# A change to a kernel

A Trainium2 kernel in raw Bass. Each change is traced through the code before it is run; then its result is given, and at the end why.

## The kernel

This version passes the check below. Parts that the changes do not touch are left out, as marked.

~~~python
from contextlib import ExitStack
import concourse.bass as bass
from concourse import mybir
F32 = mybir.dt.float32
F32R = mybir.dt.float32r
BF16 = mybir.dt.bfloat16
ALU = mybir.AluOpType
ACT = mybir.ActivationFunctionType
AX = mybir.AxisListType
P = 128
EPS = 1e-5
MASKED = -1e30
NEVER = -3e38
class Tally:
    def __init__(self, sem):
        self.sem, self.base, self.n = sem, 0, 0
    @property
    def at(self):
        return self.base + self.n
    def mark(self, ins):
        ins.then_inc(self.sem, 1)
        self.n += 1
    def restart(self, base):
        self.base, self.n = base, 0
def early_fusion_kernel(nc, x, txt, tok_W, tok_b, tok_pos, tok_cls, ln_w, W_qk, W_o, wte,
                        gate_w, gate_b, bias, Wu, bu, Wg, bg, Wd, bd, sWu, sbu, sWg, sbg, sWd, sbd, out):
    B, C, HI, WI = x.shape
    NTXT, E = txt.shape[1:]
    PS = 16
    G = HI // PS
    NIMG = 1 + G * G
    S = NIMG + NTXT
    TAIL = S - P
    NH = W_qk.shape[0]
    EB = E - P
    V = wte.shape[0]
    NE = Wu.shape[0]
    HID = Wu.shape[2]
    PAIRS = B // 2
    GRP = 4
    UPB = NH // GRP
    UPP = 2 * UPB
    SP = P + 64
    CW = 2 * S
    TT = 2 * TAIL
# ... lines 46 to 58 stand in the diff
    ROUTE = 2.5
    NW = NE + 1
    with ExitStack() as ctx:
        def sb(name, shape, dt=F32):
            return ctx.enter_context(nc.sbuf_tensor(name, shape, dt))
        def sem(name):
            return ctx.enter_context(nc.semaphore(name))
        bank = [ctx.enter_context(nc.psum_tensor(f"bank{n}", [P, 512], F32)) for n in range(8)]
        ident = sb("ident", [P, P])
        identb = sb("identb", [P, P], BF16)
        cmask = sb("cmask", [P, P], BF16)
        tmask = sb("tmask", [P, 64], BF16)
        mhalf = sb("mhalf", [P, 4])
# ... lines 72 to 88 stand in the diff
                n *= d
# ... lines 90 to 98 stand in the diff
        lnw = sb("lnw", [P, E])
        gwa = sb("gwa", [P, NE])
        gwb = sb("gwb", [64, NE])
# ... lines 102 to 109 stand in the diff
        z = sb("z", [P, 2, 2, E])
        st = sb("st", [P, 4, 6])
# ... lines 112 to 116 left out
        xa = sb("xa", [P, 2, SP])
        xb = sb("xb", [P, 2, SP])
        qa = part_of(area_a, 0, P, 2, 3, NH, 64)
        qb = part_of(area_b, 0, P, 2, 3, NH, 64)
# ... lines 121 to 123 left out
        pm = sb("pm", [P, 2, GRP, P])
        pt = sb("pt", [P, 2, 2, S])
# ... lines 126 to 132 stand in the diff
        fa = part_of(area_a, 0, P, PAIRS, CW)
        fb = part_of(area_a, PAIRS * CW, P, PAIRS, CW)
        xf = hin[:].rearrange("p b c e -> p (b c e)").rearrange("p (i t e) -> p i t e", i=PAIRS, t=3)
# ... lines 136 to 144 left out
        PAD = 8
# ... lines 146 to 151 stand in the diff
        wrb = sb("wrb", [P, 2, 2, HID])
        wdn = sb("wdn", [P, 2, E])
# ... lines 154 to 160 stand in the diff
        xbh = sb("xbh", [P, PAIRS, CW], F32R)
        xbl = sb("xbl", [P, PAIRS, CW], F32R)
        wah = sb("wah", [P, 2, 2, HID], F32R)
        wal = sb("wal", [P, 2, 2, HID], F32R)
# ... lines 165 to 186 stand in the diff
        s_w2 = sem("s_w2")
# ... lines 188 to 193 left out
        xnT_ready = sem("xnT_ready")
        qa_ready = sem("qa_ready")
        qb_ready = sem("qb_ready")
# ... lines 197 to 209 left out
        ot_act = sem("ot_act")
# ... lines 211 to 217 stand in the diff
        avg_psum = sem("avg_psum")
        avg_ready = sem("avg_ready")
        c_psum = sem("c_psum")
# ... lines 221 to 233 left out
        bias_added = sem("bias_added")
# ... lines 235 to 245 left out
        out_done = sem("out_done")
        dve_own = sem("dve_own")
        pool_own = sem("pool_own")
# ... lines 249 to 273 stand in the diff
            sp.dma_start(gwa[:], gate_w[0:P, :]).then_inc(s_small2, 16)
            sp.dma_start(gwb[:], gate_w[P:E, :]).then_inc(s_small2, 16)
            sp.dma_start(gbb[:], gate_b.rearrange("(a e) -> a e", a=1).broadcast_to([P, NE])).then_inc(s_small2, 16)
# ... lines 277 to 285 stand in the diff
                    sp.dma_start(wrb[0:64, slot, c, :], w[P:E, :]).then_inc(w_in[slot], 16)
                    sp.dma_start(wrb[64:P, slot, c, :], w[P:E, :]).then_inc(w_in[slot], 16)
            def load_down(slot, dn, b1, b2):
                sp.dma_start(wdn[:, slot, :], dn).then_inc(wd_in[slot], 16)
                sp.dma_start(bcol[:, slot, 0:1], b1).then_inc(wd_in[slot], 16)
                sp.dma_start(bcol[:, slot, 1:2], b2).then_inc(wd_in[slot], 16)
# ... lines 292 to 297 left out
            def split_done(k):
                sp.wait_ge(wal_ready, k + 1)
                sp.wait_ge(wbs_ready, k + 1)
# ... lines 301 to 306 left out
            with sp.Fori(0, (NE - 2) // 2) as j:
                sp.wait_ge(down_done, 16 * j + 8)
# ... lines 309 to 311 left out
                sp.wait_ge(down_done, 16 * j + 16)
# ... lines 313 to 315 left out
            sp.wait_ge(down_done, 8 * (NE - 1))
# ... lines 317 to 326 stand in the diff
            wte_v = wte[0:P * WROWS, :].rearrange("(p c r) e -> c p r e", p=P, r=WR)
            own.mark(pool.memset(ident[:], 0.0))
            own.mark(pool.memset(cmask[:], 0.0))
            own.mark(pool.memset(tmask[:], 0.0))
# ... lines 331 to 333 left out
            pool.wait_ge(pool_own, own.at)
            own.mark(pool.affine_select(out=ident[:], in_=ident[:], compare_op=ALU.not_equal, fill=1.0,
                                        base=0, pattern=[[-1, P]], channel_multiplier=1))
            own.mark(pool.affine_select(out=cmask[:], in_=cmask[:], compare_op=ALU.is_ge, fill=MASKED,
                                        base=0, pattern=[[-1, P]], channel_multiplier=1))
# ... lines 339 to 344 stand in the diff
            own.mark(pool.affine_select(out=upper[:], in_=upper[:], compare_op=ALU.is_gt, fill=1.0,
                                        base=64, pattern=[[0, 1]], channel_multiplier=-1))
            own.mark(pool.affine_select(out=sign[:], in_=sign[:], compare_op=ALU.is_gt, fill=-1.0,
                                        base=64, pattern=[[0, 1]], channel_multiplier=-1))
            own.mark(pool.memset(mhalf[:], -0.5))
# ... lines 350 to 407 stand in the diff
                pool.wait_ge(xfT_dve, 2 * i + 2)
                pool.tensor_tensor(xbl[:, i], fb[:, i], xbh[:, i].bitcast(F32), ALU.subtract).then_inc(x_low, 1)
            for i in range(PAIRS - 1):
                rstd(3, PAIRS + i + 1)
# ... lines 412 to 422 left out
            with pool.Fori(0, NE // 2 - 1) as j:
                w_low(0, 2 * j + 2)
                w_low(1, 2 * j + 3)
# ... lines 426 to 454 stand in the diff
                act.activation(xb[0:64, b, :], bank[7][0:64, SP:2 * SP], ACT.Copy).then_inc(xnT_ready, 1)
# ... lines 456 to 467 left out
            def prob_out(u, U):
                act.wait_ge(turned_main, U + 1)
                at = 0 if u < UPB else TAIL
                act.activation(pT0[:, :, at:at + P], bank[2][:, :].rearrange("p (j t) -> p j t", j=GRP),
                               ACT.Copy).then_inc(probT_main, 1)
            def mix_out(u, U):
                g, b = u % UPB, u // UPB
# ... lines 475 to 496 stand in the diff
                    exps(u + 1, U + u + 1)
                    if u >= 1:
                        mix_out(u - 1, U + u - 1)
# ... lines 500 to 505 stand in the diff
                prob_out(5, U + 5)
# ... lines 507 to 512 stand in the diff
            act.wait_ge(avg_psum, 1)
            def features_act(i):
                act.wait_ge(xfT_psum, i + 1)
                act.activation(fa[:, i, :], bank[i % 2][:, 0:CW], ACT.Copy).then_inc(xfT_act, 1)
                act.activation(xah[:, i, :], bank[i % 2][:, 0:CW], ACT.Copy).then_inc(xfT_act, 1)
# ... lines 518 to 527 left out
            act.activation(wah[:, 0], wra[:, 0], ACT.Copy).then_inc(wh_ready, 1)
            act.activation(wbt[:], wrb[:, 0], ACT.Copy, scale=sign[:, 0:1]).then_inc(wh_ready, 1)
# ... lines 530 to 535 left out
            def w_high(slot, loads):
                act.wait_ge(w_in[slot], 16 * WLOADS * loads)
                act.activation(wah[:, slot], wra[:, slot], ACT.Copy).then_inc(wh_ready, 1)
                act.activation(wbt[:], wrb[:, slot], ACT.Copy, scale=sign[:, 0:1]).then_inc(wh_ready, 1)
# ... lines 540 to 557 left out
            for q in range(NT // 4):
# ... lines 559 to 608 stand in the diff
                    pe.wait_ge(xnT_ready, 2 * bt)
                pe.transpose(bank[7][:, 0:P], z[:, b, 0, 0:P], ident[:])
                pe.transpose(bank[7][:, P:SP], z[0:64, b, 1, 0:P], ident[0:64, 0:64])
                pe.transpose(bank[7][0:64, SP:SP + P], z[:, b, 0, P:E], ident[:])
                pe.transpose(bank[7][0:64, SP + P:2 * SP], z[0:64, b, 1, P:E], ident[0:64, 0:64]).then_inc(xnT_psum, 1)
            def scores(u, U):
                g, b = u % UPB, u // UPB
                h = GRP * g
                main = bank[0][:, :].rearrange("p (j t) -> p j t", j=GRP)
# ... lines 618 to 696 left out
            def project(U, between=()):
                pe.wait_ge(ot_act, U + UPP)
                pe.wait_ge(ot_dve, 2 * (U + UPB))
# ... lines 700 to 710 left out
            turn_in(1, 1, 0)
# ... lines 712 to 732 stand in the diff
                for u in range(UPP - 1):
                    queries_in(2 * i + (u + 1) // UPB, (u + 1) % UPB)
                    scores(u + 1, U + u + 1)
                    if u >= 1:
# ... lines 737 to 748 stand in the diff
                if not last:
# ... lines 750 to 752 left out
                if last:
                    pe.wait_ge(s_small2, 96)
# ... lines 755 to 761 stand in the diff
            def products(dst, c, i, k):
                o = dst[:, 0:CW]
# ... lines 764 to 838 left out
        def _(dve):
            own = Tally(dve_own)
# ... lines 841 to 879 stand in the diff
            dve.scalar_tensor_tensor(out=w2a[:], in0=w2a[:], scalar=SCALE, in1=w2a[:], op0=ALU.mult,
                                     op1=ALU.mult).then_inc(s_w2, 1)
# ... lines 882 to 891 stand in the diff
                    own.mark(dve.bn_stats(st[0:src.shape[0], t, :], src))
                dve.wait_ge(dve_own, own.at)
# ... lines 894 to 896 left out
                dve.wait_ge(dve_own, own.at)
                dve.tensor_scalar(ve[:, 0:n], mv[:, 0:n, 1], add, None, ALU.add).then_inc(var_ready, 1)
            def norm_begin(h):
                stats_begin([h[:, 0, 0, :], h[:, 0, 1, :], h[:, 1, 0, :], h[:, 1, 1, :]], EPS * EPS / (1.0 + EPS))
            def norm_end(i, h):
                dve.wait_ge(rstd_ready, i + 1)
                for b in range(2):
# ... lines 904 to 906 left out
                    dve.wait_ge(dve_own, own.at)
                    dve.tensor_tensor(z[:, b], z[:, b], lnw[:].rearrange("p (a e) -> p a e", a=1)
                                      .broadcast_to([P, 2, E]), ALU.mult).then_inc(z_ready, 1)
# ... lines 910 to 912 left out
            def queries(b, bt, groups=range(UPB)):
                dve.wait_ge(xnT_ready, 2 * bt + 2)
                for h in range(GRP * groups[0], GRP * (groups[-1] + 1)):
                    last = dve.tensor_scalar(qa[:, b, :, h, :], xa[:, b, :].rearrange("p (c t) -> p c t", c=3),
                                             w2a[:, h:h + 1], None, ALU.mult)
                    if h % GRP == GRP - 1:
                        last.then_inc(qa_ready, 1)
# ... lines 920 to 938 left out
            def tails_out(u, U):
                at = P if u < UPB else 0
# ... lines 941 to 953 left out
            def residual(i):
                for t in range(3):
                    dve.wait_ge(wo_done, 2 * i + (1 if t < 2 else 2))
                    n, m = COLS[t][1], t // 2
                    src = bank[4][:, t * E:(t + 1) * E] if t < 2 else bank[5][0:n, 0:E]
# ... lines 959 to 988 left out
            def w_stack(slot, k):
                dve.wait_ge(wh_ready, 2 * k + 2)
                dve.scalar_tensor_tensor(out=wbs[:, slot], in0=wrb[:, slot], scalar=upper[:, 0:1],
                                         in1=wbt[:].bitcast(F32), op0=ALU.mult, op1=ALU.add).then_inc(wbs_ready, 1)
            def fuse(n, st_):
# ... lines 994 to 998 left out
                dve.scalar_tensor_tensor(out=hidT[:, sl, 0:CW], in0=bank[2 + sl][:, 0:CW],
                                         scalar=bcol[:, (n // PAIRS) % 2, 1:2], in1=sil[:, sl, :], op0=ALU.add,
                                         op1=ALU.mult).then_inc(hid_ready, 1)
            def features_out(i):
# ... lines 1003 to 1017 stand in the diff
                    divide(u, U + u)
                    maxima(u + 1, U + u + 1)
                    if u >= 1:
# ... lines 1021 to 1037 stand in the diff
                        if u == 3:
                            keep(0, i + 1)
                            queries(0, 2 * i + 2, [0])
                        if u == 4:
                            queries(0, 2 * i + 2, [1, 2])
                divide(5, U + 5)
# ... lines 1044 to 1049 stand in the diff
                mix_out(5, U + 5)
                if not last:
# ... lines 1052 to 1084 left out
            def rows(v, n):
# ... lines 1086 to 1098 left out
            def first_four(v, n):
# ... lines 1100 to 1108 left out
                side, step = 0, 1
                while step < n:
                    link(dve.tensor_tensor(scan[:, 1 - side, :, PAD:PAD + n], scan[:, side, :, PAD:PAD + n],
                                           scan[:, side, :, PAD - step:PAD - step + n], ALU.add))
                    side, step = 1 - side, 2 * step
# ... lines 1114 to 1132 left out
            def gather(n, st_, e):
                sl, i = n % 2, n % PAIRS
                for t in range(3):
# ... lines 1136 to 1138 left out
                    src = bank[4 + sl][:, t * E:(t + 1) * E] if t < 2 else bank[6 + sl][0:TT, 0:E]
# ... lines 1140 to 1206 left out
~~~

## The check

Each version is built for the chip and then run in the instruction-level simulator with its race detector on. The run must end, and the outputs must be finite and agree with the reference within bounds. A version can fail by a data race, a semaphore race, a deadlock, NaN or inf, wrong values, a read of memory that it has not written, or a refusal by the build. The simulator fills memory that was never written with NaN and refuses most reads of bytes that still belong to an earlier tile. The race detector takes semaphore waits and drains, with what follows from them, as order. Queue order serves between TensorE's matmuls and transposes, except in the row-tile case below; on another engine it does not order a compute instruction's write after an earlier compute instruction's read, whatever the distance. It also counts as data races, when nothing orders them, two engines on one PSUM bank and 32-partition quadrant, reads included; two matmuls from different row tiles of one tiling mode into one bank and quadrant; and two Pool instructions in which different Q7 cores both read or both write the same 16 partitions, the cores being counted from each operand's start partition. A wait on an engine's compute instruction covers its earlier compute instructions. Most reads of SBUF or PSUM bytes last written under another tensor's name are refused, padding included.

## Change 1, to the kernel above

~~~diff
--- before.py
+++ after.py
@@ -46,13 +46,15 @@
     COLS = [(0, P), (CW - P, P), (P, TT)]
     NCH = NH * E // P
     SCALE = float(E) ** -0.5
-    KC = C * PS * PS // P
-    BG = B * G
+    IMG = HI * WI // PS
+    HALF = PS // 2
+    PATCH = C * PS
     WROWS = V // P
-    WR = 49
+    WR = 14
+    NCHUNK = WROWS // WR
     WREST = V - P * WROWS
-    assert TAIL <= 64 and EB == 64 and HID == P and WROWS == WR * B and NH == GRP * UPB
-    assert PAIRS == 4
+    assert TAIL <= 64 and EB == 64 and HID == P and WROWS == WR * NCHUNK and NH == GRP * UPB
+    assert PAIRS == 4 and PATCH == 48 and G * G <= 64
     NT = 3 * PAIRS
     TG = NE // 2
     TOPK = 4
@@ -72,17 +74,18 @@
         vmean = sb("vmean", [P, 1])
         nregi = sb("nregi", [P, 2], mybir.dt.int32)
         nregf = sb("nregf", [P, 2])
-        firsthalf = sb("firsthalf", [P, 1])
+        shift = sb("shift", [P, 2])
         nreg = sb("nreg", [P, 2])
         nnreg = sb("nnreg", [P, 2])
         upper = sb("upper", [P, 1])
         sign = sb("sign", [P, 1])
-        wtok = sb("wtok", [P, KC, E])
+        wtok = sb("wtok", [2 * PATCH, HALF, E])
         tokb = sb("tokb", [P, 2])
         posr = sb("posr", [P, 2, 4 * G * G])
-        posx = sb("posx", [P, 2, G, B, G])
+        posx = sb("posx", [P, 2, P])
+        postab = sb("postab", [P, E])
         area_a = sb("area_a", [P, 2 * NH * SP])
-        area_b = sb("area_b", [P, C * PS * WI])
+        area_b = sb("area_b", [P, 2 * NH * SP])
         def part_of(area, at, *shape):
             n = 1
             for d in shape[1:]:
@@ -90,9 +93,8 @@
             names = "abcd"[:len(shape) - 1]
             dims = {c: d for c, d in zip(names, shape[1:])}
             return area[0:shape[0], at:at + n].rearrange(f"p ({' '.join(names)}) -> p {' '.join(names)}", **dims)
-        wo_raw = part_of(area_a, 0, P, 2, NCH, P)
-        xpat = part_of(area_b, 0, BG, C, G, PS * PS)
         woT = sb("woT", [P, NCH, E])
+        wo_low = sb("wo_low", [64, NCH, P])
         wqk = sb("wqk", [NH, E])
         w2a = sb("w2a", [P, NH])
         w2b = sb("w2b", [64, NH])
@@ -102,8 +104,6 @@
         gbb = sb("gbb", [P, NE])
         rbias = sb("rbias", [P, NE])
         bdx = sb("bdx", [NW, E])
-        patT = sb("patT", [P, 2, KC, BG])
-        emb = sb("emb", [BG, G, E])
         hin = sb("hin", [P, B, 2, E])
         htail = sb("htail", [P, PAIRS, E])
         R = sb("R", [P, NT, E])
@@ -126,7 +126,10 @@
         pT0 = sb("pT0", [P, GRP, S])
         pT1 = sb("pT1", [P, GRP, TAIL])
         oT = sb("oT", [P, NCH, CW])
-        ximg = oT[0:BG].rearrange("p c t -> p (c t)")[:, 0:C * PS * WI].rearrange("p (c w) -> p c w", c=C)
+        xflat = oT[0:2 * PATCH].rearrange("p c t -> p (c t)")[:, 0:B * IMG]
+        ximg = xflat.rearrange("p (b s) -> p b s", b=B)
+        wo_raw = [R[:].rearrange("p t e -> p (t e)").rearrange("p (c k) -> p c k", c=NCH), wo_low]
+        wbar = sb("wbar", [P, 3, E])
         wrest = sb("wrest", [P, E])
         avg = sb("avg", [P, 2])
         cbc = sb("cbc", [P, E])
@@ -146,6 +149,7 @@
         scan = sb("scan", [P, 2, NT, PAD + NE])
         wts = sb("wts", [P, NT, NW])
         wT = part_of(area_b, 0, NW, NT, P)
+        emb_bank = [bank[n] for n in (6, 5, 3, 2)]
         wT_bank = [bank[n] for n in (0, 2, 1)]
         bias_bank = [bank[n] for n in (3, 0, 2, 1, 4, 6)]
         wra = sb("wra", [P, 2, 2, HID])
@@ -154,7 +158,7 @@
         bcol = sb("bcol", [P, 2, 2])
         sil = part_of(area_b, NT * P, P, 2, CW)
         hidT = sb("hidT", [P, 2, CW])
-        with nc.sbuf_tensor("wacc", [P, WR, E], F32) as wacc:
+        with nc.sbuf_tensor("wacc", [P, 2, WR, E], F32) as wacc:
             pass
         xah = sb("xah", [P, PAIRS, CW], F32R)
         xal = sb("xal", [P, PAIRS, CW], F32R)
@@ -165,22 +169,19 @@
         wbs = sb("wbs", [P, 2, 2, HID], F32R)
         wbt = sb("wbt", [P, 2, HID], F32R)
         s_const = sem("s_const")
-        s_x = sem("s_x")
+        s_x = [sem(f"s_x{i}") for i in range(PAIRS)]
+        s_shift = sem("s_shift")
         s_tokw = sem("s_tokw")
-        s_xpat = sem("s_xpat")
         s_pos = sem("s_pos")
         s_wo = sem("s_wo")
         s_small = sem("s_small")
         s_small2 = sem("s_small2")
-        s_text = sem("s_text")
-        s_emb = [sem("s_emb_first"), sem("s_emb_rest")]
+        s_text = [sem("s_text_first"), sem("s_text_rest")]
         s_zero = sem("s_zero")
         s_posx = sem("s_posx")
         s_posps = sem("s_posps")
-        s_patps = sem("s_patps")
-        s_patT = sem("s_patT")
         s_embps = sem("s_embps")
-        s_embsb = sem("s_embsb")
+        s_hin = sem("s_hin")
         s_wops = sem("s_wops")
         s_woT = sem("s_woT")
         s_wqps = sem("s_wqps")
@@ -211,7 +212,8 @@
         ot_dve = sem("ot_dve")
         wo_done = sem("wo_done")
         proj_read = sem("proj_read")
-        wte_in = sem("wte_in")
+        wte_in = [sem("wte_in_even"), sem("wte_in_odd")]
+        wbar_ready = sem("wbar_ready")
         wte_rest = sem("wte_rest")
         wsum_ready = sem("wsum_ready")
         wte_fold = sem("wte_fold")
@@ -249,25 +251,33 @@
         WLOADS = 6
         DLOADS = 3
         block = ctx.enter_context(nc.Block())
+        def image_in(queue, b):
+            for c in range(C):
+                at = (0, PS, 4 * PS)[c]
+                queue.dma_start(ximg[at:at + PS, b].rearrange("p (g w) -> p g w", g=G),
+                                x[b, c].rearrange("(g p) w -> p g w", p=PS)).then_inc(s_x[b // 2], 16)
+            queue.dma_start(ximg[5 * PS:6 * PS, b].rearrange("p (g w) -> p g w", g=G)[:, :, 0:WI - HALF],
+                            x[b, C - 1].rearrange("(g p) w -> p g w", p=PS)[:, :, HALF:WI]).then_inc(s_x[b // 2], 16)
         @block.sync
         def _(sp):
-            sp.dma_start(tokb[:, 0:1], tok_b[0:P].rearrange("(e a) -> e a", a=1)).then_inc(s_pos, 16)
-            sp.dma_start(tokb[0:64, 1:2], tok_b[P:E].rearrange("(e a) -> e a", a=1)).then_inc(s_pos, 16)
-            for b in range(B // 2):
-                sp.dma_start(ximg[b * G:(b + 1) * G, :, :],
-                             x[b].rearrange("c (g p) w -> g c (p w)", p=PS)).then_inc(s_x, 16)
-            sp.dma_start(wtok[:], tok_W.rearrange("(k p) e -> p k e", p=P)).then_inc(s_tokw, 16)
-            sp.wait_ge(s_zero, 2)
             TM = P - NIMG
-            for b in range(B):
-                sp.dma_start(hin[0:1, b, 0, :], tok_cls[0]).then_inc(s_text, 16)
-                sp.dma_start(hin[NIMG:P, b, 0, :], txt[b, 0:TM, :]).then_inc(s_text, 16)
-                sp.dma_start(hin[0:TAIL, b, 1, :], txt[b, TM:NTXT, :]).then_inc(s_text, 16)
-                sp.dma_start(htail[TAIL * (b % 2):TAIL * (b % 2) + TAIL, b // 2, :], txt[b, TM:NTXT, :]).then_inc(s_text, 16)
-            sp.wait_ge(s_x, 16 * B)
+            def text_in(n, b0, b1):
+                sp.dma_start(hin[NIMG:P, b0:b1, 0, :], txt[b0:b1, 0:TM, :].rearrange("b t e -> t b e")).then_inc(s_text[n], 16)
+                sp.dma_start(hin[0:TAIL, b0:b1, 1, :], txt[b0:b1, TM:NTXT, :].rearrange("b t e -> t b e")).then_inc(s_text[n], 16)
+            image_in(sp, 0)
+            sp.wait_ge(s_zero, 1)
+            text_in(0, 0, 2)
+            sp.dma_start(hin[NIMG - 1:NIMG, :, 0, :], tok_cls[0].rearrange("a (c e) -> a c e", c=1)
+                         .broadcast_to([1, B, E])).then_inc(s_text[0], 16)
+            for b in range(2, B, 2):
+                image_in(sp, b)
+            text_in(1, 2, B)
+            tails = txt[:, TM:NTXT, :].rearrange("(i k) t e -> k t i e", k=2)
+            for k in range(2):
+                sp.dma_start(htail[TAIL * k:TAIL * k + TAIL, :, :], tails[k]).then_inc(s_text[1], 16)
             for part, rows in ((0, P), (1, 64)):
                 src = W_o[P * part:P * part + rows, :].rearrange("o (q j e) -> o q j e", q=NH // 2, j=2)
-                dst = wo_raw[0:rows, part].rearrange("o (q c) e -> o q c e", c=3)
+                dst = wo_raw[part][0:rows].rearrange("o (q c) e -> o q c e", c=3)
                 for j in range(2):
                     sp.dma_start(dst[:, :, j, :], src[:, :, j, 0:P]).then_inc(s_wo, 16)
                     sp.dma_start(dst[:, :, 2, 64 * j:64 * j + 64], src[:, :, j, P:E]).then_inc(s_wo, 16)
@@ -277,9 +287,6 @@
             sp.dma_start(rbias[:], bias.rearrange("(a e) -> a e", a=1).broadcast_to([P, NE])).then_inc(s_small2, 16)
             sp.dma_start(bdx[0:NE, :], bd).then_inc(s_small2, 16)
             sp.dma_start(bdx[NE:NW, :], sbd.rearrange("(a e) -> a e", a=1)).then_inc(s_small2, 16)
-            sp.wait_ge(s_embsb, G)
-            for b in range(B):
-                sp.dma_start(hin[1:NIMG, b, 0, :], emb[b * G:(b + 1) * G, :, :]).then_inc(s_emb[min(b // 2, 1)], 16)
             def load_in(slot, up, gt):
                 for c, w in enumerate((up, gt)):
                     sp.dma_start(wra[:, slot, c, :], w[0:P, :]).then_inc(w_in[slot], 16)
@@ -317,10 +324,10 @@
             routed_down(0, NE - 1)
             for i in range(PAIRS):
                 sp.wait_ge(bias_added, (3 * i + 2) // 2 + 1)
-                for k in range(2):
-                    sp.dma_start(out[2 * i + k, 0:P, :], R[:, 3 * i + k, :]).then_inc(out_done, 16)
-                    sp.dma_start(out[2 * i + k, P:S, :], R[TAIL * k:TAIL * k + TAIL, 3 * i + 2, :]).then_inc(out_done, 16)
-            sp.wait_ge(out_done, 16 * 4 * PAIRS)
+                both, main = slice(2 * i, 2 * i + 2), slice(3 * i, 3 * i + 2)
+                sp.dma_start(out[both, 1:NIMG, :].rearrange("b t e -> t b e"), R[0:NIMG - 1, main, :]).then_inc(out_done, 16)
+                sp.dma_start(out[both, NIMG:P, :].rearrange("b t e -> t b e"), R[NIMG:P, main, :]).then_inc(out_done, 16)
+            sp.wait_ge(out_done, 16 * 5 * PAIRS)
         @block.gpsimd
         def _(pool):
             own = Tally(pool_own)
@@ -339,6 +346,11 @@
             own.mark(pool.affine_select(out=tmask[0:64, :], in_=tmask[0:64, :], compare_op=ALU.is_ge, fill=MASKED,
                                         base=0, pattern=[[-1, 64]], channel_multiplier=1))
             pool.wait_ge(pool_own, own.at)
+            own.mark(pool.affine_select(out=cmask[:], in_=cmask[:], compare_op=ALU.not_equal, fill=MASKED,
+                                        base=-(NIMG - 1), pattern=[[0, P]], channel_multiplier=1))
+            pool.wait_ge(pool_own, own.at)
+            own.mark(pool.memset(cmask[:, NIMG - 1:NIMG], 0.0))
+            pool.wait_ge(pool_own, own.at)
             own.mark(pool.affine_select(out=tmask[64:P, :], in_=tmask[64:P, :], compare_op=ALU.is_ge, fill=MASKED,
                                         base=0, pattern=[[-1, 64]], channel_multiplier=1))
             pool.wait_ge(pool_own, own.at)
@@ -350,58 +362,51 @@
             own.mark(pool.memset(vmean[:], 1.0 / V))
             own.mark(pool.iota(nregi[:, 0:1], pattern=[[0, 1]], base=1, channel_multiplier=1))
             own.mark(pool.iota(nregi[:, 1:2], pattern=[[0, 1]], base=P + 1 - TAIL, channel_multiplier=1))
-            own.mark(pool.memset(firsthalf[:], 0.0))
+            own.mark(pool.memset(shift[:], 0.0))
             pool.wait_ge(pool_own, own.at)
-            own.mark(pool.affine_select(out=firsthalf[:], in_=firsthalf[:], compare_op=ALU.is_ge, fill=float(TAIL),
+            own.mark(pool.affine_select(out=shift[:, 0:1], in_=shift[:, 0:1], compare_op=ALU.is_ge, fill=1.0,
+                                        base=-(NIMG - 1), pattern=[[0, 1]], channel_multiplier=1))
+            own.mark(pool.affine_select(out=shift[:, 1:2], in_=shift[:, 1:2], compare_op=ALU.is_ge, fill=float(TAIL),
                                         base=-TAIL, pattern=[[0, 1]], channel_multiplier=1))
+            pool.wait_ge(pool_own, own.at)
+            own.mark(pool.affine_select(out=shift[:, 0:1], in_=shift[:, 0:1], compare_op=ALU.not_equal,
+                                        fill=-float(NIMG - 1), base=-(NIMG - 1), pattern=[[0, 1]], channel_multiplier=1))
             own.mark(pool.tensor_copy(identb[:], ident[:]))
             own.mark(pool.tensor_copy(nregf[:], nregi[:]))
             pool.wait_ge(pool_own, own.at)
-            own.mark(pool.tensor_tensor(nregf[:, 1:2], nregf[:, 1:2], firsthalf[:], ALU.add))
-            pool.wait_ge(pool_own, own.at)
-            for i in range(PAIRS):
-                own.mark(pool.memset(R[:, 3 * i + 2, :], 0.0))
+            own.mark(pool.tensor_tensor(nregf[:], nregf[:], shift[:], ALU.add))
             pool.wait_ge(pool_own, own.at)
             pool.memset(wts[:], 1.0).then_inc(s_const, 1)
-            pool.wait_ge(s_wo, 16 * 8)
-            pool.dma_start(wacc[:], wte_v[0]).then_inc(wte_in, 16)
+            def add_rows(c):
+                side = c % 2
+                if c >= 2:
+                    pool.wait_ge(wte_in[side], 16 * (c // 2))
+                    pool.dma_start(wacc[:, side], wte_v[c], accum_op=ALU.add,
+                                   max_dma_last_dim=4 * WR * E // 2).then_inc(wte_in[side], 16)
+                else:
+                    pool.dma_start(wacc[:, side], wte_v[c]).then_inc(wte_in[side], 16)
+            pool.wait_ge(s_x[0], 128)
+            pool.wait_ge(s_tokw, 64)
             pool.dma_start(wrest[0:WREST, :], wte[P * WROWS:V, :]).then_inc(wte_rest, 16)
             def rstd(n, count):
                 pool.wait_ge(var_ready, count)
                 pool.tensor_tensor(rs[:, 0:n], ve[:, 0:n], mhalf[:, 0:n], ALU.pow).then_inc(rstd_ready, 1)
-            def batch(bt, b):
-                pool.wait_ge(xnT_ready, 2 * bt + 2)
-                for h in range(0, NH, GRP):
-                    for c in range(3):
-                        last = pool.tensor_tensor(
-                            qb[0:64, b, c, h:h + GRP, :],
-                            xb[0:64, b, 64 * c:64 * c + 64].rearrange("p (a t) -> p a t", a=1).broadcast_to([64, GRP, 64]),
-                            w2b[:, h:h + GRP].rearrange("p (h a) -> p h a", a=1).broadcast_to([64, GRP, 64]), ALU.mult)
-                    last.then_inc(qb_ready, 1)
-            def add_rows(c):
-                pool.wait_ge(wte_in, 16 * c)
-                pool.dma_start(wacc[:], wte_v[bass.ds(c, 1)].rearrange("a p r e -> (a p) r e"),
-                               accum_op=ALU.add, max_dma_last_dim=4 * WR * E // 6).then_inc(wte_in, 16)
-            pool.wait_ge(s_w2, 2)
+            add_rows(0)
+            add_rows(1)
             rstd(4, 1)
             rstd(4, 2)
-            batch(1, 1)
-            add_rows(1)
-            with pool.Fori(0, PAIRS - 2) as i:
-                batch(2 * i + 2, 0)
-                add_rows(3 * i + 2)
-                batch(2 * i + 3, 1)
-                rstd(4, i + 3)
-                add_rows(3 * i + 3)
-                add_rows(3 * i + 4)
-            batch(B - 2, 0)
-            batch(B - 1, 1)
-            pool.wait_ge(wte_in, 16 * B)
-            pool.dma_start(wacc[:, 0:24, :], wacc[:, 24:48, :], accum_op=ALU.add,
-                           max_dma_last_dim=4 * 24 * E // 3).then_inc(wte_fold, 16)
-            pool.wait_ge(wte_fold, 16)
-            pool.dma_start(wacc[:, 0:12, :], wacc[:, 12:24, :], accum_op=ALU.add,
-                           max_dma_last_dim=4 * 12 * E // 2).then_inc(wte_fold, 16)
+            for c in range(2, 10):
+                add_rows(c)
+            rstd(4, 3)
+            for c in range(10, 18):
+                add_rows(c)
+            rstd(4, 4)
+            for c in range(18, NCHUNK):
+                add_rows(c)
+            for side in range(2):
+                pool.wait_ge(wte_in[side], 8 * NCHUNK)
+            pool.dma_start(wacc[:, 0], wacc[:, 1], accum_op=ALU.add,
+                           max_dma_last_dim=4 * WR * E // 2).then_inc(wte_fold, 16)
             def x_lows(i):
                 pool.wait_ge(xfT_act, 2 * i + 2)
                 pool.tensor_tensor(xal[:, i], fa[:, i], xah[:, i].bitcast(F32), ALU.subtract).then_inc(x_low, 1)
@@ -426,29 +431,19 @@
             w_low(0, NE)
         @block.scalar
         def _(act):
+            for g in range(2):
+                src = tok_W.rearrange("(q g k) e -> g q k e", g=2, k=HALF)[g]
+                act.dma_start(wtok[2 * PS * g:2 * PS * g + 2 * PS], src[0:2 * PS]).then_inc(s_tokw, 16)
+                act.dma_start(wtok[4 * PS + PS * g:5 * PS + PS * g], src[2 * PS:PATCH]).then_inc(s_tokw, 16)
+            image_in(act, 1)
             act.dma_start(posr[:, 0, :], tok_pos[0, 0:P].rearrange("d h w -> d (h w)")).then_inc(s_pos, 16)
             act.dma_start(posr[0:64, 1, :], tok_pos[0, P:E].rearrange("d h w -> d (h w)")).then_inc(s_pos, 16)
-            for b in range(B // 2, B):
-                act.dma_start(ximg[b * G:(b + 1) * G, :, :],
-                              x[b].rearrange("c (g p) w -> g c (p w)", p=PS)).then_inc(s_x, 16)
+            act.dma_start(tokb[:, 0:1], tok_b[0:P].rearrange("(e a) -> e a", a=1)).then_inc(s_pos, 16)
+            act.dma_start(tokb[0:64, 1:2], tok_b[P:E].rearrange("(e a) -> e a", a=1)).then_inc(s_pos, 16)
             act.dma_start(wqk[:], W_qk).then_inc(s_small, 16)
             act.dma_start(lnw[:], ln_w.rearrange("(a e) -> a e", a=1).broadcast_to([P, E])).then_inc(s_small, 16)
-            act.wait_ge(s_x, 16 * B)
-            act.activation(xpat[:, 1].rearrange("t g (r w) -> t g r w", w=PS),
-                           ximg[:, 1].rearrange("t (r g w) -> t g r w", g=G, w=PS), ACT.Copy).then_inc(s_xpat, 1)
-            act.activation(xpat[:, 2].rearrange("t g (r w) -> t g r w", w=PS)[:, :, PS // 2:PS],
-                           ximg[:, 2].rearrange("t (r g w) -> t g r w", g=G, w=PS)[:, :, PS // 2:PS],
-                           ACT.Copy).then_inc(s_xpat, 1)
-            for g in range(G):
-                act.wait_ge(s_patps, g + 1)
-                if g >= 2:
-                    act.wait_ge(s_embps, g - 1)
-                act.activation(patT[:, g % 2], bank[g % 2][:, 0:KC * BG].rearrange("p (k t) -> p k t", k=KC),
-                               ACT.Copy).then_inc(s_patT, 1)
-            for c in range(NCH):
-                act.wait_ge(s_wops, c + 1)
-                act.activation(woT[:, c, :], bank[4 + c % 2][:, 0:E],
-                               ACT.Copy).then_inc(s_woT if c + 1 < NCH else proj_read, 1)
+            for b in range(3, B, 2):
+                image_in(act, b)
             def turn_out(b, bt):
                 act.wait_ge(xnT_psum, bt + 1)
                 act.activation(xa[:, b, :], bank[7][:, 0:SP], ACT.Copy).then_inc(xnT_ready, 1)
@@ -475,22 +470,26 @@
                 act.wait_ge(pv_done, 3 * U + 1)
                 act.activation(oT[:, 6 * g:6 * g + 2, b * S:(b + 1) * S],
                                bank[4][:, 0:2 * S].rearrange("p (j t) -> p j t", j=2), ACT.Copy).then_inc(ot_act, 1)
+            def queries_b(b, bt, groups):
+                for g in groups:
+                    for h in range(GRP * g, GRP * g + GRP):
+                        last = act.activation(qb[0:64, b, :, h, :], xb[0:64, b, :].rearrange("p (c t) -> p c t", c=3),
+                                              ACT.Copy, scale=w2b[:, h:h + 1])
+                    last.then_inc(qb_ready, 1)
             turn_out(0, 0)
             act.wait_ge(xnT_ready, 2)
             act.wait_ge(s_w2, 2)
-            for h in range(NH):
-                last = act.activation(qb[0:64, 0, :, h, :], xb[0:64, 0, :].rearrange("p (c t) -> p c t", c=3), ACT.Copy,
-                                      scale=w2b[:, h:h + 1])
-                if h % GRP == GRP - 1:
-                    last.then_inc(qb_ready, 1)
+            queries_b(0, 0, [0])
             turn_out(1, 1)
+            queries_b(0, 0, [1])
             exps(0, 0)
+            queries_b(0, 0, [2])
+            for c in range(0, NCH, 2):
+                act.wait_ge(s_wops, c // 2 + 1)
+                act.activation(woT[:, c:c + 2, :], bank[4 + (c // 2) % 2][:, 0:2 * E].rearrange("p (c e) -> p c e", c=2),
+                               ACT.Copy).then_inc(s_woT if c + 2 < NCH else proj_read, 1)
             act.wait_ge(xnT_ready, 4)
-            for h in range(NH):
-                last = act.activation(qa[:, 1, :, h, :], xa[:, 1, :].rearrange("p (c t) -> p c t", c=3), ACT.Copy,
-                                      scale=w2a[:, h:h + 1])
-                if h % GRP == GRP - 1:
-                    last.then_inc(qa_ready, 1)
+            queries_b(1, 1, range(UPB))
             def pair(i, last):
                 U = UPP * i
                 for u in range(UPP - 1):
@@ -500,6 +499,9 @@
                     if u == 3 and not last:
                         turn_out(0, 2 * i + 2)
                     prob_out(u, U + u)
+                    if u == 4 and not last:
+                        act.wait_ge(xnT_ready, 4 * i + 6)
+                        queries_b(0, 2 * i + 2, [0, 1])
                 mix_out(4, U + 4)
                 if not last:
                     turn_out(1, 2 * i + 3)
@@ -507,6 +509,10 @@
                 if not last:
                     exps(0, U + 6)
                 mix_out(5, U + 5)
+                if not last:
+                    act.wait_ge(xnT_ready, 4 * i + 8)
+                    queries_b(0, 2 * i + 2, [2])
+                    queries_b(1, 2 * i + 3, range(UPB))
             with act.Fori(0, PAIRS - 1) as i:
                 pair(i, False)
             pair(PAIRS - 1, True)
@@ -559,50 +565,44 @@
                 act.wait_ge(wT_psum, q + 1)
                 act.activation(wT[:, 4 * q:4 * q + 4, :], wT_bank[q][0:NW, :].rearrange("p (t r) -> p t r", t=4),
                                ACT.Copy).then_inc(wT_ready, 1)
+            for i in range(PAIRS):
+                act.wait_ge(bias_added, (3 * i + 2) // 2 + 1)
+                both, main = slice(2 * i, 2 * i + 2), slice(3 * i, 3 * i + 2)
+                act.dma_start(out[both, 0:1, :].rearrange("b t e -> t b e"), R[NIMG - 1:NIMG, main, :]).then_inc(out_done, 16)
+                for k in range(2):
+                    act.dma_start(out[2 * i + k, P:S, :], R[TAIL * k:TAIL * k + TAIL, 3 * i + 2, :]).then_inc(out_done, 16)
         @block.tensor
         def _(pe):
             pe.wait_ge(s_const, 1)
-            pe.wait_ge(s_pos, 64)
-            pe.wait_ge(s_posx, 2)
-            for g in range(G):
-                o = bank[4 + g // 2][0:BG, (g % 2) * E:(g % 2 + 1) * E]
-                pe.matmul(o[:, 0:P], posx[:, 0, g].rearrange("p b h -> p (b h)"), ident[:], start=True, stop=True)
-                last = pe.matmul(o[:, P:E], posx[0:64, 1, g].rearrange("p b h -> p (b h)"), ident[0:64, 0:64],
-                                 start=True, stop=True)
-            last.then_inc(s_posps, 1)
-            pe.wait_ge(s_xpat, 4)
-            def patch_turn(g):
-                if g >= 2:
-                    pe.wait_ge(s_patT, g - 1)
-                for k in range(KC):
-                    src = xpat[:, k // 2, g, (k % 2) * P:(k % 2) * P + P]
-                    last = pe.transpose(bank[g % 2][:, k * BG:(k + 1) * BG], src, ident[0:BG, 0:BG])
-                last.then_inc(s_patps, 1)
-            def patch_embed(g):
-                o = bank[2 + g % 2]
-                pe.wait_ge(s_patT, g + 1)
-                if g >= 2:
-                    pe.wait_ge(s_embsb, g - 1)
-                for k in range(KC):
-                    last = pe.matmul(o[0:BG, 0:E], patT[:, g % 2, k, :], wtok[:, k, :], start=(k == 0), stop=(k == KC - 1))
+            pe.wait_ge(s_small, 32)
+            pe.transpose(bank[7][:, 0:NH], wqk[:, 0:P], ident[0:NH, 0:NH])
+            pe.transpose(bank[7][0:64, NH:2 * NH], wqk[:, P:E], ident[0:NH, 0:NH]).then_inc(s_wqps, 1)
+            pe.wait_ge(s_posx, 1)
+            pe.transpose(bank[4][:, 0:P], posx[:, 0, :], ident[:])
+            pe.transpose(bank[4][:, P:E], posx[0:64, 1, :], ident[0:64, 0:64]).then_inc(s_posps, 1)
+            def embed(i):
+                pe.wait_ge(s_x[i], 128)
+                pe.wait_ge(s_shift, i + 1)
+                for k in range(HALF):
+                    for half in range(2):
+                        tokens = ximg[:, 2 * i + half, k:k + PS * (G * G - 1) + 1:PS]
+                        last = pe.matmul(emb_bank[i][64 * half:64 * half + G * G, 0:E], tokens, wtok[:, k, :],
+                                         start=(k == 0), stop=(k == HALF - 1))
                 last.then_inc(s_embps, 1)
-            patch_turn(0)
-            pe.wait_ge(s_tokw, 16)
-            for g in range(G):
-                if g + 1 < G:
-                    patch_turn(g + 1)
-                patch_embed(g)
-            pe.wait_ge(s_small, 32)
-            pe.transpose(bank[6][:, 0:NH], wqk[:, 0:P], ident[0:NH, 0:NH])
-            pe.transpose(bank[6][0:64, NH:2 * NH], wqk[:, P:E], ident[0:NH, 0:NH]).then_inc(s_wqps, 1)
-            pe.wait_ge(s_wo, 16 * 8)
-            for c in range(NCH):
-                if c >= 2:
-                    pe.wait_ge(s_woT, c - 1)
-                for part, rows in ((0, P), (1, 64)):
-                    last = pe.transpose(bank[4 + c % 2][:, part * P:part * P + rows], wo_raw[0:rows, part, c, :],
-                                        ident[0:rows, 0:rows])
-                last.then_inc(s_wops, 1)
+            def output_weights():
+                pe.wait_ge(s_wo, 16 * 8)
+                pe.wait_ge(s_hin, 2)
+                for c in range(NCH):
+                    if c >= 4 and c % 2 == 0:
+                        pe.wait_ge(s_woT, c // 2 - 1)
+                    for part, rows in ((0, P), (1, 64)):
+                        last = pe.transpose(bank[4 + (c // 2) % 2][:, (c % 2) * E + part * P:(c % 2) * E + part * P + rows],
+                                            wo_raw[part][0:rows, c, :], ident[0:rows, 0:rows])
+                    if c % 2:
+                        last.then_inc(s_wops, 1)
+            pe.wait_ge(s_tokw, 64)
+            embed(0)
+            embed(1)
             def turn_in(b, bt, i):
                 pe.wait_ge(z_ready, 2 * i + b + 1)
                 if not isinstance(bt, int) or bt:
@@ -712,21 +712,24 @@
             pe.wait_ge(s_pad, 3)
             queries_in(0, 0)
             scores(0, 0)
+            embed(2)
+            embed(3)
+            output_weights()
             def mean():
                 pe.wait_ge(wsum_ready, 1)
                 pe.wait_ge(wte_rest, 16)
                 pe.wait_ge(xnT_ready, 2 * B)
-                parts = [wacc[:, r, :] for r in (0, 1, 2, WR - 1)] + [wrest[:]]
+                parts = [wacc[:, 0, r, :] for r in range(4)] + [wrest[:]]
                 for o, at, m in ((bank[7][:, 0:1], 0, P), (bank[7][0:64, 1:2], P, 64), (bank[7][64:P, 1:2], P, 64)):
                     for k, part in enumerate(parts):
                         last = pe.matmul(o, part[:, at:at + m], vmean[:], start=(k == 0), stop=(k == len(parts) - 1))
                 last.then_inc(avg_psum, 1)
             def mean_projected():
                 pe.wait_ge(avg_ready, 1)
-                for c in range(NCH):
-                    m = 0 if c % 3 < 2 else 1
-                    last = pe.matmul(bank[7][:, E:2 * E], avg[:, m:m + 1].broadcast_to([P, P]), woT[:, c, :],
-                                     start=(c == 0), stop=(c == NCH - 1))
+                pe.wait_ge(wbar_ready, 1)
+                for c in range(3):
+                    last = pe.matmul(bank[7][:, E:2 * E], avg[:, c // 2:c // 2 + 1].broadcast_to([P, P]), wbar[:, c, :],
+                                     start=(c == 0), stop=(c == 2))
                 last.then_inc(c_psum, 1)
             def pair(i, last):
                 U = UPP * i
@@ -737,12 +740,12 @@
                         mix(u - 1, U + u - 1, i)
                     if u == 3 and not last:
                         turn_in(0, 2 * i + 2, i + 1)
-                    if u == 3 and last:
+                    if u == 4 and last:
                         mean()
-                    if u == 4 and last:
-                        mean_projected()
                     turn_probs(u, U + u)
                 mix(4, U + 4, i)
+                if last:
+                    mean_projected()
                 if not last:
                     turn_in(1, 2 * i + 3, i + 1)
                 turn_probs(5, U + 5)
@@ -755,7 +758,8 @@
                     project(U, (((turn_ffn, 0),), ((turn_ffn, 1), (gate, 0), (turn_ffn, 2)), ((gate, 1),)))
                 else:
                     project(U)
-            pe.wait_ge(s_woT, NCH - 1)
+            pe.wait_ge(s_woT, NCH // 2 - 1)
+            pe.wait_ge(s_hin, PAIRS)
             with pe.Fori(0, PAIRS - 1) as i:
                 pair(i, False)
             pair(PAIRS - 1, True)
@@ -841,39 +845,26 @@
             def link(ins):
                 own.mark(ins)
                 dve.wait_ge(dve_own, own.at)
-            dve.memset(hin[:], 0.0).then_inc(s_zero, 1)
-            dve.memset(htail[:], 0.0).then_inc(s_zero, 1)
+            dve.memset(hin[:, :, 1, :], 0.0).then_inc(s_zero, 1)
+            own.mark(dve.memset(posx[:], 0.0))
             own.mark(dve.memset(lg[:], 0.0))
             own.mark(dve.memset(scan[:], 0.0))
             own.mark(dve.memset(mv[:], 1.0))
             dve.memset(xb[64:P], 0.0).then_inc(s_pad, 1)
             dve.memset(pT1[:], 0.0).then_inc(s_pad, 1)
             dve.memset(qb[64:P], 0.0).then_inc(s_pad, 1)
+            dve.wait_ge(dve_own, own.at)
             dve.wait_ge(s_pos, 64)
             for part, rows in ((0, P), (1, 64)):
-                grid = posr[0:rows, part, :].rearrange("p (h a w c) -> p h a w c", h=G, a=2, c=2)
-                for g in range(G):
-                    src = grid[:, :, 0, g, 0].rearrange("p (a h) -> p a h", a=1).broadcast_to([rows, B, G])
-                    last = dve.tensor_scalar(posx[0:rows, part, g], src, tokb[0:rows, part:part + 1], None, ALU.add)
-                last.then_inc(s_posx, 1)
+                grid = posr[0:rows, part, :].rearrange("p (h a w c) -> p h a w c", h=G, a=2, c=2)[:, :, 0, :, 0]
+                for at in (0, 64):
+                    last = dve.tensor_scalar(posx[0:rows, part, at:at + G * G].rearrange("p (h w) -> p h w", h=G), grid,
+                                             tokb[0:rows, part:part + 1], None, ALU.add)
+            last.then_inc(s_posx, 1)
             dve.wait_ge(s_const, 1)
             own.mark(dve.reciprocal(nreg[:], nregf[:]))
             dve.wait_ge(dve_own, own.at)
             own.mark(dve.tensor_scalar(nnreg[:], nreg[:], -1.0, None, ALU.mult))
-            dve.wait_ge(s_x, 16 * B)
-            dve.tensor_copy(xpat[:, 0].rearrange("t g (r w) -> t g r w", w=PS),
-                            ximg[:, 0].rearrange("t (r g w) -> t g r w", g=G, w=PS)).then_inc(s_xpat, 1)
-            dve.tensor_copy(xpat[:, 2].rearrange("t g (r w) -> t g r w", w=PS)[:, :, 0:PS // 2],
-                            ximg[:, 2].rearrange("t (r g w) -> t g r w", g=G, w=PS)[:, :, 0:PS // 2]).then_inc(s_xpat, 1)
-            dve.wait_ge(s_posps, 1)
-            for g in range(0, G, 2):
-                n = min(2, G - g)
-                own.mark(dve.tensor_copy(emb[:, g:g + n, :],
-                                         bank[4 + g // 2][0:BG, 0:n * E].rearrange("p (g e) -> p g e", g=n)))
-            dve.wait_ge(dve_own, own.at)
-            for g in range(G):
-                dve.wait_ge(s_embps, g + 1)
-                dve.tensor_tensor(emb[:, g, :], bank[2 + g % 2][0:BG, 0:E], emb[:, g, :], ALU.add).then_inc(s_embsb, 1)
             dve.wait_ge(s_wqps, 1)
             link(dve.tensor_copy(w2a[:], bank[6][:, 0:NH]))
             link(dve.tensor_copy(w2b[:], bank[6][0:64, NH:2 * NH]))
@@ -882,10 +873,20 @@
             dve.scalar_tensor_tensor(out=w2b[:], in0=w2b[:], scalar=SCALE, in1=w2b[:], op0=ALU.mult,
                                      op1=ALU.mult).then_inc(s_w2, 1)
             dve.wait_ge(s_w2, 2)
-            dve.wait_ge(s_text, 16 * 4 * B)
-            dve.wait_ge(s_emb[0], 32)
+            dve.wait_ge(s_posps, 1)
+            link(dve.tensor_copy(postab[:], bank[4][:, 0:E]))
             dve.wait_ge(s_small, 32)
             link(dve.tensor_scalar(lnw[:], lnw[:], (1.0 + EPS) ** -0.5, None, ALU.mult))
+            def shift_in(i):
+                dve.wait_ge(s_x[i], 128)
+                at, n = 2 * i * IMG, 2 * IMG - HALF
+                dve.tensor_copy(xflat[2 * PS:4 * PS, at:at + n], xflat[0:2 * PS, at + HALF:at + HALF + n]).then_inc(s_shift, 1)
+            def embeds_out(i):
+                dve.wait_ge(s_embps, i + 1)
+                for half in range(1):
+                    rows = slice(64 * half, 64 * half + G * G)
+                    last = dve.tensor_tensor(hin[0:G * G, 2 * i + half, 0, :], emb_bank[i][rows, 0:E], postab[rows, :], ALU.add)
+                last.then_inc(s_hin, 1)
             def stats_begin(tiles, add):
                 n = len(tiles)
                 for t, src in enumerate(tiles):
@@ -1003,15 +1004,27 @@
                 dve.wait_ge(xfT_psum, i + 1)
                 dve.tensor_copy(fb[:, i, :], bank[2 + i % 2][:, 0:CW]).then_inc(xfT_dve, 1)
                 dve.tensor_copy(xbh[:, i, :], bank[2 + i % 2][:, 0:CW]).then_inc(xfT_dve, 1)
+            shift_in(0)
+            shift_in(1)
+            embeds_out(0)
+            dve.wait_ge(s_text[0], 48)
+            dve.wait_ge(s_hin, 1)
             norm_begin(hin[:, 0:2])
+            embeds_out(1)
             norm_end(0, hin[:, 0:2])
-            queries(0, 0)
+            queries(0, 0, [0])
+            shift_in(2)
+            shift_in(3)
+            queries(0, 0, [1, 2])
             keep(0, 0)
             keep(1, 0)
-            dve.wait_ge(s_emb[1], 16 * (B - 2))
+            dve.wait_ge(s_text[1], 64)
+            dve.wait_ge(s_hin, 2)
             norm_begin(hin[:, 2:4])
             maxima(0, 0)
-            dve.wait_ge(xnT_ready, 4)
+            embeds_out(2)
+            embeds_out(3)
+            queries(1, 1)
             def pair(i, last, norms):
                 U = UPP * i
                 for u in range(UPP - 1):
@@ -1021,17 +1034,18 @@
                         mix_out(u - 1, U + u - 1)
                     tails_out(u, U + u)
                     if last:
-                        if u == 2:
-                            dve.wait_ge(wte_fold, 32)
-                            link(dve.tensor_tensor(wacc[:, 0:6, :], wacc[:, 0:6, :], wacc[:, 6:12, :], ALU.add))
-                            dve.tensor_tensor(wacc[:, 0:3, :], wacc[:, 0:3, :], wacc[:, 3:6, :],
+                        if u == 1:
+                            dve.tensor_reduce(wbar[:], woT[:].rearrange("p (q c) o -> p c o q", c=3), AX.X,
+                                              ALU.add).then_inc(wbar_ready, 1)
+                        if u == 3:
+                            rows = wacc[:, 0]
+                            dve.wait_ge(wte_fold, 16)
+                            link(dve.tensor_tensor(rows[:, 0:7, :], rows[:, 0:7, :], rows[:, 7:14, :], ALU.add))
+                            dve.tensor_tensor(rows[:, 0:3, :], rows[:, 0:3, :], rows[:, 4:7, :],
                                               ALU.add).then_inc(wsum_ready, 1)
-                        if u == 3:
+                        if u == 4:
                             dve.wait_ge(avg_psum, 1)
                             dve.tensor_copy(avg[:], bank[7][:, 0:2]).then_inc(avg_ready, 1)
-                        if u == 4:
-                            dve.wait_ge(c_psum, 1)
-                            link(dve.tensor_copy(cbc[:], bank[7][:, E:2 * E]))
                     if not last:
                         if u == 1:
                             norm_end(i + 1, hin[:, 2 * i + 2:2 * i + 4] if isinstance(i, int) else hin[:, bass.ds(2 * i + 2, 2)])
@@ -1044,6 +1058,8 @@
                 mix_out(4, U + 4)
                 tails_out(5, U + 5)
                 if last:
+                    dve.wait_ge(c_psum, 1)
+                    link(dve.tensor_copy(cbc[:], bank[7][:, E:2 * E]))
                     correct(0)
                 if not last:
                     maxima(0, U + 6)
~~~

### Trace

1. The diff, hunk by hunk.
   - Constants: IMG, HALF = 8, PATCH = 48, WR = 14, NCHUNK replace KC, BG and WR = 49.
   - SBUF: `shift`, `wtok` [96,8,E], `posx`, `postab`, `wo_low`, `wbar` are new or reshaped; `patT`, `emb`, `xpat` go; `ximg` is a view of `oT[0:96]`; `wo_raw` moves into `R` and `wo_low`; `wacc` has two sides.
   - PSUM: `emb_bank` = banks 6, 5, 3, 2.
   - Semaphores: `s_x`, `s_text`, `wte_in` become lists; `s_shift`, `s_hin`, `wbar_ready` are new.
   - SP: images, text, class row, tails, W_o; the output is split between SP and Act.
   - Pool: the mask for class row 49, the shift vector, the `R` memsets removed, the chunk accumulation rewritten.
   - Act: token weights, odd images, `queries_b`, paired `woT` copies.
   - PE: the `wqk` transposes move to bank 7, the position transposes to bank 4; `embed`, `output_weights`, the mean through `wbar`.
   - DVE: memset only of `hin[:, :, 1, :]`, `postab`, `shift_in`, `embeds_out`, and the tail of the pipeline.

2. Image loads. G*G is at most 64, and the SBUF view has G groups of WI columns. With G = 7, WI = 112, IMG = 784. `image_in` issues three full loads and one shifted load, four per image, thus 8 x 16 = 128 per pair, which matches `pe.wait_ge(s_x[i], 128)`. Rows go to 0:16, 16:32, 64:80 and 80:96. The shifted load leaves the last 8 columns of each 112 unwritten. Does a matmul read them? `k:k + PS * (G * G - 1) + 1:PS` with k at most 7 reads columns 0 to 7 of each 16, at most 103 in each 112, and 104 are written. Closed by that index.

3. `shift_in(0)`: n = 1568 - 8 = 1560, the source runs 8 to 1568, the destination is rows 32:64 at 0 to 1560. The last read of the second image is 784 + 7 + 768 = 1559. Covered. The copy starts at partitions 0 and 32 but has one SBUF input, so the two-input quadrant rule does not apply. PE waits `s_shift, i + 1`.

4. The position table. `posx` is zeroed, DVE waits for its own count, then writes columns 0:49 and 64:113. The PE transposes into `bank[4][:, 0:P]` and `[:, P:E]` after `s_posx` 1. The DVE waits `s_posps` 1 and copies 128 partitions, all written. A later write of bank 4 in `output_weights` waits `s_hin, 2`, which follows the copy on DVE. Closed.

5. The query weights. The PE now has `pe.transpose(bank[7][:, 0:NH], wqk[:, 0:P], ...)` and `pe.transpose(bank[7][0:64, NH:2 * NH], ...)` with `s_wqps` incremented. Who reads them? DVE does `dve.wait_ge(s_wqps, 1)`, then the unchanged lines `link(dve.tensor_copy(w2a[:], bank[6][:, 0:NH]))` and `link(dve.tensor_copy(w2b[:], bank[6][0:64, NH:2 * NH]))`. The producer moved to bank 7 and the consumer still names bank 6.

6. What is in bank 6 then? In the printed PE program the earlier writes are none: the old `bank[4 + g // 2]` writes that reached banks 4 to 7 are removed. The next writer of bank 6 is `embed(0)` through `emb_bank[0]`. It waits `s_shift, 1`, which DVE raises in `shift_in(0)`, after the two copies and the `s_w2` waits in DVE order. So `embed(0)` cannot come before the read, nor race with it. The read of bank 6 on all 128 partitions meets memory that was never written, on every schedule. `w2a` would hold NaN.

7. Is this instead a PSUM race? DVE reading bank 6 has no partner: the PE is at bank 7 or 4, and bank 6's first matmul is held by step 6. No conflict.

8. `embeds_out`. It has `for half in range(1):`, so only half 0 runs, writing `hin[0:49, 2i, 0, :]`. For i = 0 that is batch 0; for i = 3 batch 6. Batches 1, 3, 5 and 7 get rows 49 (the class row) and 50:128 (text) only. Who else writes rows 0:49 of the odd ones? The full memset of `hin` became `dve.memset(hin[:, :, 1, :], 0.0)`, and the old loads from `emb` are removed. No one. `norm_begin(hin[:, 0:2])` passes `h[:, 1, 0, :]` to `bn_stats` over 128 partitions, so rows 0:49 of batch 1 are read unwritten. This is a second fault of the same kind, later on DVE than step 5, since `shift_in(0)` and `norm_begin` follow the `w2a` copies.

9. PSUM embedding groups. Half 0 writes partitions 0:49 (quadrants 0 and 1), half 1 writes 64:113 (quadrants 2 and 3). Their start flags clear different quadrants, so interleaving them in one bank is sound. Bank 5 from `embed(1)` is read by `embeds_out(1)` before `output_weights` uses it, by `s_hin, 2`. Banks 3 and 2 are followed by `pe.wait_ge(s_hin, PAIRS)` before the pair loop.

10. `ximg` inside `oT`: `embed(2)` and `embed(3)` precede every mixing matmul on PE, and the printed Act write of `oT` waits `pv_done`, so its write follows those reads. Closed for Act; the DVE writer is in left-out lines.

11. `wacc`: chunk c waits 16*(c//2) on its side, so one transfer per side is in flight. With V's rows 392 per partition, WROWS = 49 * 8 = 392 and NCHUNK = 28: the final wait is 8 * 28 = 224 = 14 x 16 per side. The fold is then one DMA, `wte_fold` 16. DVE adds rows 7:14 to 0:7, then 4:7 into 0:3, leaving 0 to 3, which `range(4)` reads. Closed.

12. Outputs: per pair SP issues two and Act issues three, five times 16, equal to `16 * 5 * PAIRS`. `bias_added` gates both queues. `wo_raw` in `R` is read by PE before the pair loop, and the residual follows `wo_done`. No stall is seen on the way to step 5: `s_small` 32 comes from two Act loads, `s_const` from Pool without a wait on DVE.

13. Weighing. Two faults are certain: the DVE copy of the never-written bank 6, and the odd batches' image rows left unwritten in `hin`. The first is met first. Both are reads of memory that nothing has written; NaN would be their consequence. No race or stall comes earlier in the printed lines. The forecast is a read of unwritten memory at the `w2a` copy, with NaN as the nearest alternative name for it.

Verdict before the run: it reads memory that it has not written, or goes out of bounds (chance of passing: 2 in 100).

### Result

The version read memory that it had not written, or went out of bounds.

~~~text
RuntimeError: Attempt to read data for psum tensor bank6 (id: 7) accessed memory that's uninitialized
~~~

## Trying a fix

Steps 5 and 6 found it: the message's `bank6` is the source of the `w2a` copy, while the `wqk` transposes now fill bank 7. Both copies need bank 7. Step 8's `range(1)` also leaves odd batches' rows 0:49 unwritten, so it becomes `range(2)`.

~~~diff
--- before.py
+++ after.py
@@ -867,6 +867,6 @@
             own.mark(dve.tensor_scalar(nnreg[:], nreg[:], -1.0, None, ALU.mult))
             dve.wait_ge(s_wqps, 1)
-            link(dve.tensor_copy(w2a[:], bank[6][:, 0:NH]))
-            link(dve.tensor_copy(w2b[:], bank[6][0:64, NH:2 * NH]))
+            link(dve.tensor_copy(w2a[:], bank[7][:, 0:NH]))
+            link(dve.tensor_copy(w2b[:], bank[7][0:64, NH:2 * NH]))
             dve.scalar_tensor_tensor(out=w2a[:], in0=w2a[:], scalar=SCALE, in1=w2a[:], op0=ALU.mult,
                                      op1=ALU.mult).then_inc(s_w2, 1)
@@ -884,5 +884,5 @@
             def embeds_out(i):
                 dve.wait_ge(s_embps, i + 1)
-                for half in range(1):
+                for half in range(2):
                     rows = slice(64 * half, 64 * half + G * G)
                     last = dve.tensor_tensor(hin[0:G * G, 2 * i + half, 0, :], emb_bank[i][rows, 0:E], postab[rows, :], ALU.add)
~~~

Both copies now read what `s_wqps` announces, and `turn_in` reuses bank 7 only after `z_ready`, which follows them on DVE. With two halves, all eight batches get rows 0:49, and `s_hin` still rises once per pair. The second half reads partitions 64:113 and has only one SBUF input. The remaining risk is a fault hidden behind these, in left-out lines or in the many reordered bank and buffer uses. Chance of passing: 88 in 100.

The patched version passed the check.

The run confirms that the two edits together close the unwritten reads; neither was tested alone, and the patched version was not run on a chip. The patch cures both faults and adds no wait. It gives up nothing of the change, and the printed lines show no other place to mend. The tries' 49 and 113 rest on step 2's guess that G is 7.

## Why change 1 failed

The check's text decides it: a version can fail by a read of memory that it has not written, and the DVE copy from bank 6 here is such a read. Before the change the transposes filled the bank that the copies name, and a full memset and the loads from `emb` covered `hin`.

A chip would be harmed (not run): by the Trainium skill's PSUM page a kernel starts with the data the previous one left, or zeros in a fresh process. `w2a` and `w2b` would scale the queries from that, without an error.

The trace in hindsight. The forecast was right. Steps 5 and 6 decide the case and hold. Step 8's second fault, `for half in range(1):`, is real and met later; the patched version has `range(2)`. Step 2's "With G = 7" is a guess, as the input shapes are not printed, and the 49, 784 and 1559 rest on it. Step 10 leaves the DVE writer of `oT` open. Step 12 judges `wo_raw` in `R` without the body of `keep`, and `s_const` with Pool lines left out. The patched version, which leaves those parts as they are, settles these doubts for the simulator only.

To carry over. When a producer is moved to another PSUM bank, find every reader behind its semaphore and compare bank names: the wait can be satisfied while the reader still names the old bank, which then holds other data or, as here, nothing that the kernel has written.
